# A change to a kernel

A Trainium2 kernel in raw Bass. Each change is traced through the code before it is run; then its result is given, and at the end why.

## The inputs

From the reference program:

~~~python
kernel_name = 'mk_seq_postln_d1_jaxref_r4_f06ab0'
_drawn_inputs = setup_inputs
def setup_inputs(seed: int=0):
    np.random.seed(seed)
    _w = jnp.asarray
    def _L0_attn_setup():
        import jax, jax.numpy as jnp
        import numpy as np
        D_MODEL = 256
        D_STATE = 128
        BATCH = 16
        SEQ = 512
        LN_EPS = 1e-05
        key = jax.random.key(seed)
        ks = jax.random.split(key, 4)
        x = jax.random.normal(ks[0], (BATCH, SEQ, D_MODEL), dtype=jnp.float32)
        A = jax.random.normal(ks[1], (D_STATE, D_STATE), dtype=jnp.float32) * 0.01
        B = jax.random.normal(ks[2], (D_STATE, D_MODEL), dtype=jnp.float32) * 0.01
        C = jax.random.normal(ks[3], (D_MODEL, D_STATE), dtype=jnp.float32) * 0.01
        D = jnp.ones((D_MODEL,), dtype=jnp.float32)
        gamma = jnp.ones((D_MODEL,), dtype=jnp.float32)
        beta = jnp.zeros((D_MODEL,), dtype=jnp.float32)
        return {'x': x, 'A': A, 'B': B, 'C': C, 'D': D, 'gamma': gamma, 'beta': beta}
    _L0_attn_in = _L0_attn_setup()
    def _L0_ffn_setup():
        import jax, jax.numpy as jnp
        import numpy as np
        B, S, H = (2, 1024, 256)
        I = 128
        E = 8
        TOPK = 2
        NGROUP = 2
        TOPK_GROUP = 1
        ROUTED_SCALE = 1.0
        def _silu(x):
            return x * jax.nn.sigmoid(x)
        key = jax.random.key(seed)
        ks = jax.random.split(key, 9)
        def w(k, shape, s=0.05):
            return jax.random.normal(k, shape, dtype=jnp.float32) * s
        return {'hidden_states': jax.random.normal(ks[0], (B, S, H), dtype=jnp.float32), 'router_weight': w(ks[1], (E, H)), 'correction_bias': w(ks[2], (E,)), 'w_gate': w(ks[3], (E, H, I)), 'w_up': w(ks[4], (E, H, I)), 'w_down': w(ks[5], (E, I, H)), 'sw_gate': w(ks[6], (H, I)), 'sw_up': w(ks[7], (H, I)), 'sw_down': w(ks[8], (I, H))}
    _L0_ffn_in = _L0_ffn_setup()
    _d = {'L0_attn_x': _L0_attn_in['x'], 'L0_attn_A': _L0_attn_in['A'], 'L0_attn_B': _L0_attn_in['B'], 'L0_attn_C': _L0_attn_in['C'], 'L0_attn_D': _L0_attn_in['D'], 'L0_attn_gamma': _L0_attn_in['gamma'], 'L0_attn_beta': _L0_attn_in['beta'], 'L0_ffn_router_weight': _L0_ffn_in['router_weight'], 'L0_ffn_correction_bias': _L0_ffn_in['correction_bias'], 'L0_ffn_w_gate': _L0_ffn_in['w_gate'], 'L0_ffn_w_up': _L0_ffn_in['w_up'], 'L0_ffn_w_down': _L0_ffn_in['w_down'], 'L0_ffn_sw_gate': _L0_ffn_in['sw_gate'], 'L0_ffn_sw_up': _L0_ffn_in['sw_up'], 'L0_ffn_sw_down': _L0_ffn_in['sw_down']}
    _x0 = _d['L0_attn_x']
    _d['L0_attn_x'] = jax.random.normal(jax.random.fold_in(jax.random.key(seed), 1), (2, 2048, 256), dtype=_x0.dtype)
    del _x0
    return _d
def setup_inputs(seed=0):
    import zlib
    import numpy as np
    out = dict(_drawn_inputs(seed))
    spreads = {'L0_attn_D': (1.0, 0.2), 'L0_attn_gamma': (1.0, 0.2), 'L0_attn_beta': (0.0, 0.1)}
    factors = {'L0_attn_A': 8.0, 'L0_attn_B': 6.224, 'L0_attn_C': 5.965}
    for name, (base, spread) in spreads.items():
        noise = np.random.default_rng([zlib.crc32(name.encode()), seed]).standard_normal(out[name].shape)
        drawn = base * np.exp(spread * noise) if base else spread * noise
        out[name] = jnp.asarray(drawn.astype(out[name].dtype))
    for name, factor in factors.items():
        out[name] = (out[name] * factor).astype(out[name].dtype)
    return out
~~~

## The kernel

This version passes the check below. Parts that the changes do not touch are left out, as marked.

~~~python
from contextlib import ExitStack
import concourse.bass as bass
from concourse import mybir
ALU = mybir.AluOpType
ACT = mybir.ActivationFunctionType
F32 = mybir.dt.float32
F16 = mybir.dt.float16
I32 = mybir.dt.int32
U32 = mybir.dt.uint32
AX_X = mybir.AxisListType.X
P = 128
LN_EPS = 1e-5
MET = 2.0 ** -20
def ssm_moe_kernel(nc, x, A, B, C, D, gamma, beta, router_weight, correction_bias,
                   w_gate, w_up, w_down, sw_gate, sw_up, sw_down, comb_dram, out):
    NB, S, DM = x.shape
    NS = A.shape[0]
    E, _, I = w_gate.shape
    KT = DM // P
    L = NB * S // P
    NCH = P // NB
    T4 = 4
    G = L // T4
    GT = T4 * P
    E1 = E + 1
    EPG = E // 2
# ... lines 27 to 29 left out
    WTOP = 14
    HTOP = 2.0 ** 15 / (DM * DM * 4)
    CHECKS = ((G - 2, 16), (G - 1, 24))
    PAIRS = [(q * EPG + a, q * EPG + b) for q in range(2) for a in range(EPG) for b in range(a + 1, EPG)]
    NC = len(PAIRS)
    CAP = L * P
    W = 2 * DM + 12
    GATES, IDX = 2 * DM, 2 * DM + E
# ... lines 38 to 54 left out
    PARTS = 8
    assert len(CHECKS) == 2
    def plan():
        seq = []
        def put(*tokens):
            seq.extend(tokens)
        def iterations():
            for i in range(NT + 5):
                def of(name, lag):
# ... lines 64 to 74 left out
        def scan(n=1):
            put(*steps[:n])
            del steps[:n]
        scan(2)
        put(("dm", 0), ("ds", 0), ("dc", 0), ("dl", 0))
        scan(2)
        put(("A", 0), ("M", 0), ("r", 0), ("S", 0), ("b", 0), ("B", 0), ("R", 0))
        scan(T4)
        put(("A", 1), ("X", 0, 0), ("X", 0, 1))
# ... lines 84 to 125 stand in the diff
    PLAN = plan()
    def tile_bank(j):
        return j % 2
    RING = 12
# ... lines 130 to 133 left out
    with ExitStack() as ctx:
        def sb(name, shape, dt=F32):
            return ctx.enter_context(nc.sbuf_tensor(name, shape, dt))
        def sem(name):
# ... lines 138 to 144 stand in the diff
        states = sb("states", [P, L, P])
        run_state = sb("run_state", [P, 2, P])
# ... lines 147 to 149 left out
        met_row = sb("met_row", [P, 1])
        met_one = sb("met_one", [1, 1])
        fits = sb("fits", [1, 1])
        met = sb("met", [1, 1], I32)
# ... lines 154 to 175 left out
        chbias_bc = sb("chbias_bc", [P, E])
        w32 = sb("w32", [P, 2 * E1 * KT * I])
# ... lines 178 to 183 left out
        wpow = sb("wpow", [P, 3])
        wscale = sb("wscale", [P, 3])
# ... lines 186 to 188 left out
        u_inv = sb("u_inv", [P, 1])
        wd16 = sb("wd16", [P, 2, E, DM], F16)
# ... lines 191 to 196 stand in the diff
            return xT[:, half, :, :].rearrange("p l c -> p (l c)")[:, s * W:(s + 1) * W]
        def trows(j):
            half, s = slot_of(j) // (RING // 2), slot_of(j) % (RING // 2)
            assert j % 2 == 0 and s + 1 < RING // 2
            return xT[:, half, :, :].rearrange("p l c -> p (l c)")[:, s * W:(s + 2) * W].rearrange("p (t w) -> p t w", t=2)
        x2T = xT[:, :, :, :].rearrange("p k l c -> p k (l c)")
        def x2cols(g):
            return x2T[:, :, g * GT:(g + 1) * GT].bitcast(F16).rearrange("p k (a t) -> p a k t", a=2)
# ... lines 205 to 207 left out
        st3 = sb("st3", [P, 2, 2, 6])
        mv3 = sb("mv3", [P, 2, 2, 2])
# ... lines 210 to 240 stand in the diff
        tiles_f = sb("tiles_f", [P, 2, NC])
        cum3 = sb("cum3", [P, NC, NC])
# ... lines 243 to 254 left out
        tot = sb("tot", [P, 1])
        sg = sb("sg", [P, 2, 2 * P])
        h = sb("h", [P, 3, 2 * P])
        xTt = sb("xTt", [P, 2, 2 * KT, P], F16)
        tsg = sb("tsg", [P, 2, 2, I])
# ... lines 260 to 266 stand in the diff
        ps_scan = bank[0:2]
        ps_xT, ps_mats = bank[2:6], bank[6:8]
        ps_c, ps_x2, ps_route = bank[2:4], bank[4], bank[5]
# ... lines 270 to 283 left out
        x_in = [sem(f"x_in{i}") for i in range(G)]
        x_rest = sem("x_rest")
        AB_in, Cr_in, D_in, vecs_in = sem("AB_in"), sem("Cr_in"), sem("D_in"), sem("vecs_in")
        w_in = [sem(f"w_in{i}") for i in range(3)]
        const_step, consts = sem("const_step"), sem("consts")
        AB_turned, AB_done, Cr_turned, Cr_done = sem("AB_turned"), sem("AB_done"), sem("Cr_turned"), sem("Cr_done")
        xT_turned, xT_first, xT_done = sem("xT_turned"), sem("xT_first"), sem("xT_done")
        seed_clear, scan_mm, scan_tanh = sem("seed_clear"), sem("scan_mm"), sem("scan_tanh")
        res_done = sem("res_done")
        wmax_part, wmax_turned, wtop_done, wpow_ready = sem("wmax_part"), sem("wmax_turned"), sem("wtop_done"), sem("wpow_ready")
        wstep, w_high, weights_ready = sem("wstep"), sem("w_high"), sem("weights_ready")
        c_done, st1_done, mv1_done, scaled1 = sem("c_done"), sem("st1_done"), sem("mv1_done"), sem("scaled1")
# ... lines 296 to 304 stand in the diff
        up_done, silu_done, h_done, down_done, zbase_done = (
            sem("up_done"), sem("silu_done"), sem("h_done"), sem("down_done"), sem("zbase_done"))
        row_in = [sem(f"row_in{s}") for s in range(RING)]
        out_sent = [sem(f"out_sent{s}") for s in range(RING)]
        tx_turned, tx_kept, tup_done, tsilu_done, th_ready, th_turned, th_kept, ty_done = (
            sem("tx_turned"), sem("tx_kept"), sem("tup_done"), sem("tsilu_done"), sem("th_ready"), sem("th_turned"), sem("th_kept"), sem("ty_done"))
        dmax_ready, dsum_done, dscale_step, dhigh_ready, dlow_ready, th_high = (
            sem("dmax_ready"), sem("dsum_done"), sem("dscale_step"), sem("dhigh_ready"), sem("dlow_ready"), sem("th_high"))
        tgate_step, tw_ready, where_ready, z2_done, st3_done, mv3_done, rstd3_step, rstd3_ready, out_ready = (
            sem("tgate_step"), sem("tw_ready"), sem("where_ready"), sem("z2_done"), sem("st3_done"), sem("mv3_done"), sem("rstd3_step"),
            sem("rstd3_ready"), sem("out_ready"))
        rows_known, diag_ready = sem("rows_known"), sem("diag_ready")
        met_step, met_part, met_turned, met_known = sem("met_step"), sem("met_part"), sem("met_turned"), sem("met_known")
        sl_in, sl_w, sl_tr, sl_cp, fb_mm, fb_tanh, fb_kept = (
            sem("sl_in"), sem("sl_w"), sem("sl_tr"), sem("sl_cp"), sem("fb_mm"), sem("fb_tanh"), sem("fb_kept"))
        sl_pe, sl_act, sl_dve, sl_pool, sl_out = sem("sl_pe"), sem("sl_act"), sem("sl_dve"), sem("sl_pool"), sem("sl_out")
# ... lines 321 to 330 left out
        NVEC = 3
        FIRST = 2
# ... lines 333 to 339 stand in the diff
        sl_s = th_[:, 1, 0, :]
        SL_PE, SL_ACT, SL_DVE, SL_POOL = 4 + 2 * E1, 3 + E1, 41 + 2 * E1, 9
        block = ctx.enter_context(nc.Block())
        @block.sync
        def _(sp):
            def load_x(n):
                parts = [(0, 2, x_in[n]), (2, 4, x_rest)] if n == 0 else [(0, 4, x_in[n])]
                for t0, t1, arrived in parts:
                    part = slice(n * T4 + t0, n * T4 + t1)
                    sp.dma_start(xres[:, part, :], x_dram[:, part, :]).then_inc(arrived, 16)
# ... lines 350 to 409 left out
        def _(pe):
# ... lines 411 to 467 left out
            def project(g):
# ... lines 469 to 471 left out
                for t in range(T4):
                    dst = ps_c[t // 2][:, (t % 2) * DM:(t % 2 + 1) * DM]
                    pe.matmul(dst, states[:, g * T4 + t, :], CT[:, :, :].rearrange("p k d -> p (k d)"),
                              start=True, stop=False, skip_group_check=True)
                    for k in range(KT):
                        last = pe.matmul(dst[:, k * P:(k + 1) * P], xT[:, k, g * T4 + t, :], D_diag[:, k, :],
# ... lines 478 to 480 left out
            def turn_x2(g, half):
# ... lines 482 to 484 left out
                for t in range(2):
                    for a in range(2):
                        for k in range(KT):
                            last = pe.transpose(x2_turn[:, a, k, t * P:(t + 1) * P],
                                                rows16[:, g * T4 + 2 * half + t, a, k * P:(k + 1) * P], ident16[:, :])
                last.then_inc(x2_turned, 1)
            def logits(g):
                pe.wait_ge(x2_kept, 2 * g + 2)
                if g:
                    pe.wait_ge(slots_ready, g)
                else:
                    pe.wait_ge(dscale_step, 1)
                for t in range(T4):
                    n = 0
                    for px, pw in ((0, 0), (0, 1), (1, 0)):
                        for k in range(KT):
                            last = pe.matmul(ps_route[:, t * E:(t + 1) * E], x2cols(g)[:, px, k, t * P:(t + 1) * P],
                                             rw16[:, pw, k, :], start=(n == 0), stop=(n == 3 * KT - 1))
# ... lines 503 to 509 stand in the diff
                pe.matmul(dst, before16[:, :], tiles_.rearrange("p t e -> p (t e)"), start=True, stop=False, skip_group_check=True)
                for d in range(1, T4):
                    pe.matmul(dst[:, d * NC:], ones16[:, :], tiles_[:, 0:T4 - d, :].rearrange("p t e -> p (t e)"),
                              start=False, stop=(d == T4 - 1), skip_group_check=True)
                for t in range(T4):
                    last = pe.matmul(ps_route[:, 128:128 + NC], ones16[:, :], tiles_[:, t, :], start=(t == 0), stop=(t == T4 - 1))
                last.then_inc(ranks_done, 1)
            def up(n):
                if n:
                    pe.wait_ge(h_done, n if n < 3 else n - 1)
                g, half = n // 2, n % 2
                pe.wait_ge(x2_kept, n + 1)
                cols = x2cols(g)[:, :, :, half * 2 * P:(half + 1) * 2 * P]
                for i in range(2):
                    m = 0
                    for k in range(KT):
                        for pw, px in ((0, 0), (0, 1), (1, 0)):
                            last = pe.matmul(ps_gu(n)[:, i * 2 * P:(i + 1) * 2 * P], w16[:, pw, E, k, i, :], cols[:, px, k, :],
# ... lines 528 to 530 left out
            def down(n):
# ... lines 532 to 536 left out
                for t in range(2):
                    last = pe.matmul(ps_y[:, t * DM:(t + 1) * DM], h[:, n % 3, t * P:(t + 1) * P], wd[:, E, :], start=True, stop=True)
# ... lines 539 to 543 left out
            def turn_tile(j):
# ... lines 545 to 550 left out
                for a in range(2):
                    for k in range(KT):
                        last = pe.transpose(ps_tx(j)[:, a, k, :], row[:, a, k * P:(k + 1) * P], ident16[:, :])
# ... lines 554 to 565 left out
            def up_tile(j):
# ... lines 567 to 573 left out
                for r, e in enumerate(pair[j]):
                    m = 0
                    for k in range(KT):
                        for pw, px in ((0, 0), (0, 1), (1, 0)):
                            if r == 0 and m == 3 and j + 1 < NT and j + 1 not in pair:
                                know(j + 1)
                            last = pe.matmul(ps_tu(j)[:, r, :, :].rearrange("p w i -> p (w i)"), xTt[:, j % 2, 2 * px + k, :],
# ... lines 581 to 584 left out
            def turn_h(j):
# ... lines 586 to 592 left out
                for r in range(2):
                    last = pe.transpose(ps_th(j)[:, r * P:(r + 1) * P], th_[:, j % 2, r, :], ident[:, :])
                last.then_inc(th_turned, 1)
            def down_tile(j):
# ... lines 597 to 605 left out
                for r, e in enumerate(pair[j]):
                    for pw, ph in ((0, 0), (0, 1), (1, 0)):
                        last = pe.matmul(ps_ty(j), thT[:, j % 2, ph, r, :], wd16[:, pw, bass.ds(e, 1), :].rearrange("p o d -> p (o d)"),
# ... lines 609 to 611 left out
            for token in PLAN:
# ... lines 613 to 637 left out
                    turn_h(n)
                elif kind == "d":
# ... lines 640 to 646 stand in the diff
            with pe.If(runs_met == 0):
                pe.wait_ge(sl_in, 16 * G)
                for l in range(L):
                    pe.wait_ge(sl_cp, l + 1)
                    for k in range(KT):
                        last = pe.transpose(bank[2][:, k * P:(k + 1) * P], xres[:, l, k * P:(k + 1) * P], ident[:, :])
                    last.then_inc(sl_tr, 1)
# ... lines 654 to 666 left out
                with pe.Fori(0, L) as l:
# ... lines 668 to 670 left out
                    for k in range(KT):
                        last = pe.transpose(bank[3][:, k * P:(k + 1) * P], sl_b[:, k * P:(k + 1) * P], ident[:, :])
                    last.then_inc(sl_pe, 1)
                    pe.wait_ge(sl_act, l * SL_ACT + 2)
                    for k in range(KT):
                        last = pe.matmul(bank[4][:, 0:E], sl_t[:, k * P:(k + 1) * P], rwT[:, k, :],
                                         start=(k == 0), stop=(k == KT - 1))
                    last.then_inc(sl_pe, 1)
                    for e in range(E1):
# ... lines 680 to 683 left out
                        for i, w in enumerate((wg, wu)):
                            for k in range(KT):
                                last = pe.matmul(bank[5][:, i * P:(i + 1) * P], w[:, e, k, :], sl_t[:, k * P:(k + 1) * P],
# ... lines 687 to 693 left out
        def _(act):
            act.wait_ge(seed_clear, 1)
            nc.scalar.activation(act_warm[:, :], seed[:, 0, 0:1], ACT.Silu)
            def step(s, dst):
# ... lines 698 to 712 left out
            def second(g, half):
# ... lines 714 to 718 left out
                act.wait_ge(x2_ready, g * T4 + 2 * half + 2)
                tiles_ = slice(g * T4 + 2 * half, g * T4 + 2 * half + 2)
                nc.scalar.activation(rows16[:, tiles_, 0, :], xskip[:, tiles_, :], ACT.Copy, scale=XS).then_inc(x2_high, 1)
            def keep_x2(g, half):
                act.wait_ge(x2_turned, 2 * g + half + 1)
                nc.scalar.activation(x2cols(g)[:, :, :, half * 2 * P:(half + 1) * 2 * P], x2_turn[:, :, :, :], ACT.Copy
# ... lines 725 to 731 stand in the diff
                if n >= 2:
                    act.wait_ge(h_done, n - 1)
# ... lines 734 to 777 left out
            with act.If(runs_met == 0):
# ... lines 779 to 790 left out
                with act.Fori(0, L) as l:
# ... lines 792 to 794 left out
                    nc.scalar.activation(sl_t, bank[3][:, 0:DM], ACT.Copy).then_inc(sl_act, 1)
                    act.wait_ge(sl_pe, l * SL_PE + 3)
                    nc.scalar.activation(th[:, 0, :], bank[4][:, 0:E], ACT.Tanh, scale=0.5).then_inc(sl_act, 1)
# ... lines 798 to 801 left out
        def _(dve):
            tt, ts = nc.vector.tensor_tensor, nc.vector.tensor_scalar
            stt, reduce = nc.vector.scalar_tensor_tensor, nc.vector.tensor_reduce
            nc.vector.memset(seed[:, :, :], 0.0).then_inc(seed_clear, 1)
            nc.vector.memset(fb_state[:, :, :], 0.0).then_inc(seed_clear, 1)
            nc.vector.memset(pad[:, 0:IDX], 0.0)
# ... lines 808 to 818 stand in the diff
            nc.vector.tensor_copy(AT[:, :], ps_mats[0][:, 0:P])
            nc.vector.tensor_copy(BT[:, :, :].rearrange("p k n -> p (k n)"), ps_mats[0][:, P:(KT + 1) * P]).then_inc(AB_done, 1)
# ... lines 821 to 824 left out
            def greatest(i):
                reduce(wmax[:, i:i + 1], WEIGHTS[i][0].rearrange("p k i -> p (k i)"), AX_X, ALU.max, apply_absolute_value=True).then_inc(wmax_part, 1)
            def scales():
                dve.wait_ge(wmax_turned, 1)
                reduce(wtop[:, 0:1], ps_mats[0][0:3, 0:P], AX_X, ALU.max).then_inc(wtop_done, 1)
                dve.wait_ge(wtop_done, 1)
                ts(wtop[:, 1:2], wtop[:, 0:1], 2.0 ** -60, None, ALU.max).then_inc(wtop_done, 1)
                dve.wait_ge(wtop_done, 2)
                ts(wdiag[:, :], ident[0:3, 0:3], wtop[:, 1:2], None, ALU.mult).then_inc(wtop_done, 1)
                dve.wait_ge(wmax_turned, 2)
                nc.vector.tensor_copy(wpow[:, :], ps_mats[0][:, P:P + 3]).then_inc(wpow_ready, 1)
                dve.wait_ge(wpow_ready, 1)
                ts(wpow[:, :].bitcast(I32), wpow[:, :].bitcast(I32), 0x7F800000, None, ALU.bitwise_and).then_inc(wpow_ready, 1)
                dve.wait_ge(wpow_ready, 2)
                ts(wscale[:, :].bitcast(I32), wpow[:, :].bitcast(I32), -1.0, float((2 * 127 + WTOP) << 23),
                   ALU.mult, ALU.add).then_inc(wstep, 1)
                ts(g_un[:, :], wpow[:, 0:1], UN, None, ALU.mult).then_inc(wstep, 1)
# ... lines 842 to 848 stand in the diff
                dve.wait_ge(w_high, done)
                stt(parts[:, 1, :, :], flat, wscale[:, i:i + 1], parts[:, 0, :, :], ALU.mult, ALU.subtract).then_inc(weights_ready, 1)
# ... lines 851 to 900 left out
            def low(g, half):
                dve.wait_ge(x2_high, 2 * g + half + 1)
# ... lines 903 to 909 stand in the diff
                tt(more[:, 0:T, :], by2[:, :, :, 0], by2[:, :, :, 1], ALU.max)
                then(tt(both[:, 0:T, :], by2[:, :, :, 0], by2[:, :, :, 1], ALU.add))
                more2 = more[:, 0:T, :].rearrange("p t (q a) -> p t q a", a=2)
                both2 = both[:, 0:T, :].rearrange("p t (q a) -> p t q a", a=2)
                tt(top[:, 0:T, :], both2[:, :, :, 0], both2[:, :, :, 1], ALU.max)
                then(tt(across[:, 0:T, :], more2[:, :, :, 0], more2[:, :, :, 1], ALU.add))
                then(tt(top[:, 0:T, :], top[:, 0:T, :], across[:, 0:T, :], ALU.max))
                tt(mask[:, 0:T, 0:1], top[:, 0:T, 0:1], top[:, 0:T, 1:2], ALU.is_ge)
# ... lines 918 to 926 stand in the diff
                    then(nc.vector.max(top8[:, t, :], choice[:, t, :]), wait=(t == T - 1))
                carry()
                for t in range(T):
# ... lines 930 to 956 stand in the diff
                tt(place[:, :, :], ps_route[:, 64:64 + T4 * NC].rearrange("p (t e) -> p t e", t=T4),
                   place0[:, :].unsqueeze(1).to_broadcast([P, T4, NC]), ALU.add).then_inc(slot_step, 1)
                dve.wait_ge(slot_step, g * SLOT_STEPS + 1)
# ... lines 960 to 968 stand in the diff
                def then(ins):
                    nonlocal table_steps
                    table_steps += 1
                    ins.then_inc(table_step, 1)
                    dve.wait_ge(table_step, table_steps)
                def summed(which):
                    tt(cmp4[:, :, 0:J, :], cmp[:, 0:J, :].unsqueeze(1).to_broadcast([P, 2, J, NC]),
                       delta[:, which:which + 2, :].unsqueeze(2).to_broadcast([P, 2, J, NC]), ALU.mult).then_inc(table_step, 1)
                def summing(which):
                    nonlocal table_steps
                    summed(which)
                    table_steps += 1
                    dve.wait_ge(table_step, table_steps)
# ... lines 982 to 988 stand in the diff
                    then(ts(cnt_i[:, 1, :], cnt_i[:, 0, :], 7, None, ALU.arith_shift_right))
                    tt(delta[:, 1, :], limit[:, 1:NC + 1], limit[:, 0:NC], ALU.subtract)
                    then(nc.vector.tensor_copy(tiles_, cnt_i[:, 1, :]))
                    if c:
                        then(tt(tiles_, tiles_, emit[:, 0:NC], ALU.subtract))
                elif part == 1:
# ... lines 995 to 1052 left out
            def add_shared(n):
                tiles_ = slice(2 * n, 2 * n + 2)
                dve.wait_ge(down_done, n + 1)
                tt(xskip[:, tiles_, :], ps_y[:, :].rearrange("p (t d) -> p t d", t=2), xskip[:, tiles_, :], ALU.add
                   ).then_inc(zbase_done, 1)
            def tile_weights(j):
                both_ = trows(j)
                for k in (j, j + 1):
                    dve.wait_ge(row_in[slot_of(k)], 16 * (use_of(k) + 1))
# ... lines 1062 to 1069 stand in the diff
                    dve.wait_ge(th_turned, j - 1)
                dve.wait_ge(tw_ready, j // 2 + 1)
                for r in range(2):
                    stt(th_[:, j % 2, r, :], ps_tu(j)[:, r, 1, :], tw[:, j % 4, r:r + 1], tsg[:, j % 2, r, :], ALU.mult, ALU.mult
# ... lines 1074 to 1078 left out
            def tile_sum(j):
# ... lines 1080 to 1083 left out
                stt(z2, ps_ty(j), y_un[:, 0:1], z2, ALU.mult, ALU.add).then_inc(z2_done, 1)
                if i >= 2:
                    dve.wait_ge(rstd3_ready, i - 1)
                dve.wait_ge(z2_done, j + 1)
                nc.vector.bn_stats(st3[:, i % 2, t, :], z2).then_inc(st3_done, 1)
# ... lines 1089 to 1095 stand in the diff
                if kind == "M":
                    if n == 0:
                        dve.wait_ge(weights_ready, 3)
                    first(n)
                elif kind == "S":
# ... lines 1101 to 1132 left out
                elif kind == "meet":
                    dve.wait_ge(scan_tanh, 2 * L)
                    tt(met_diff[:, :, :], states[:, L - 1, :].rearrange("p (b c) -> p b c", b=NB)[:, :, 0:NCH - 1],
                       seed[:, :, 1:NCH], ALU.subtract).then_inc(met_step, 1)
# ... lines 1137 to 1142 stand in the diff
            reduce(met_one[:, :], ps_c[0][0:1, 0:P], AX_X, ALU.max).then_inc(met_step, 1)
# ... lines 1144 to 1150 stand in the diff
                dve.wait_ge(fb_kept, NCH * L)
                with dve.Fori(0, L) as l:
                    done = 0
                    def then(ins, wait=True):
                        nonlocal done
                        done += 1
                        ins.then_inc(sl_dve, 1)
                        if wait:
                            dve.wait_ge(sl_dve, l * SL_DVE + done)
                    def carry():
# ... lines 1161 to 1204 left out
                    if not isinstance(l, int):
                        dve.wait_ge(sl_dve, l * SL_DVE + done)
# ... lines 1207 to 1210 left out
        def _(pool):
# ... lines 1212 to 1215 left out
            nc.gpsimd.affine_select(out=ident[:, :], in_=ident[:, :], compare_op=ALU.not_equal, fill=1.0, base=0,
                                    pattern=[[-1, P]], channel_multiplier=1).then_inc(consts, 1)
            nc.gpsimd.memset(ones16[:, :], 1.0)
# ... lines 1219 to 1225 stand in the diff
            nc.gpsimd.tensor_copy(ident16[:, :], ident[:, :])
            nc.gpsimd.affine_select(out=lower[:, :, :], in_=lower[:, :, :], compare_op=ALU.is_ge, fill=0.0, base=0,
                                    pattern=[[1, NC], [-1, NC]], channel_multiplier=0)
            nc.gpsimd.affine_select(out=before16[:, :], in_=before16[:, :], compare_op=ALU.is_gt, fill=0.0, base=0,
# ... lines 1230 to 1244 left out
            for k in range(KT):
                last = nc.gpsimd.tensor_scalar(D_diag[:, k, :], ident[:, :], D_col[:, k:k + 1], None, ALU.mult)
# ... lines 1247 to 1252 left out
            def rsqrt(mv_sem, need, moments, scale, step_sem, done, ready, centred=True):
# ... lines 1254 to 1258 left out
                pool.wait_ge(step_sem, done + 1)
                ins = nc.gpsimd.tensor_tensor(scale[:, 1, :], scale[:, 0, :], neghalf[:, 0:n], ALU.pow)
                if not centred:
                    ins.then_inc(ready, 1)
                    return
# ... lines 1264 to 1293 stand in the diff
                nc.gpsimd.indirect_dma_start(out=xs_dram, out_offset=bass.IndirectOffsetOnAxis(ap=slot_i[:, l:l + 1], axis=0),
                                             in_=rows[:, l, :], in_offset=None,
                                             bounds_check=NC * CAP - 1, oob_is_err=False).then_inc(scattered[g], 16)
# ... lines 1297 to 1307 left out
            for token in PLAN:
                kind, n = token[0], token[1]
                if kind == "r":
                    rsqrt(mv1_done, (n + 1) * T4, mv[:, 0, :, :], rstd[:, 0, :, :], rstd_step, steps, rstd1_ready, centred=False)
                    steps += 1
# ... lines 1313 to 1320 stand in the diff
                    tile_rsqrt(n)
                elif kind == "os":
                    send(n)
            pool.wait_ge(met_known, 1)
            runs_met = pool.value_load(met[0:1, 0:1], min_val=0, max_val=1)
            with pool.If(runs_met == 0):
                with pool.Fori(0, L) as l:
                    for k, after in enumerate((4, 10, 31 + 2 * E1 + 2)):
# ... lines 1329 to 1331 left out
                        nc.gpsimd.tensor_tensor(rstd[:, 0, 1, 0:1], rstd[:, 0, 0, 0:1], neghalf[:, 0:1], ALU.pow).then_inc(sl_pool, 1)
# ... lines 1333 to 1354 left out
~~~

## The check

Each version is built for the chip and then run in the instruction-level simulator with its race detector on. The run must end, and the outputs must be finite and agree with the reference within bounds. A version can fail by a data race, a semaphore race, a deadlock, NaN or inf, wrong values, a read of memory that it has not written, or a refusal by the build. The simulator fills memory that was never written with NaN and refuses most reads of bytes that still belong to an earlier tile.

## Change 1, to the kernel above

~~~diff
--- before.py
+++ after.py
@@ -84,42 +84,46 @@
         def period(p):
             g, o = p - 1, p - 2
             n = 2 * g
-            more = p + 1 < G
             put(("M", p), ("r", p))
             if o >= 0:
                 put(("P", o))
             for half in range(2):
-                if more:
-                    scan()
+                scan()
                 put(("Y", g, half), ("T", g, half), ("K", g, half))
             if o >= 0:
                 put(("E", o), *[("V", o, t) for t in range(T4)])
             put(("S", p), ("U", n), ("s", n), ("L", g), ("Q", g), ("U", n + 1), ("s", n + 1))
-            if more:
-                scan()
+            scan()
             put(("b", p), ("H", n), ("W", n), ("B", p), ("R", p), ("Z", n), ("H", n + 1))
-            if more:
-                scan()
+            scan()
             put(("W", n + 1))
-            if more:
-                put(("A", p + 1))
-            else:
-                put(("meet", 0))
-            put(("D", g), ("w", g), ("X", p, 0), ("X", p, 1), ("Z", n + 1))
-        for p in range(1, G):
+            put(("A", p + 1))
+            put(("D", g), ("X", p, 0), ("X", p, 1), ("Z", n + 1))
+        def last_period(p):
+            g, o = p - 1, p - 2
+            n = 2 * g
+            put(("M", p), ("r", p), ("P", o))
+            for half in range(2):
+                put(("Y", g, half), ("T", g, half), ("K", g, half))
+            put(("E", o), *[("V", o, t) for t in range(T4)])
+            put(("S", p), ("U", n), ("s", n), ("L", g), ("Q", g), ("U", n + 1), ("s", n + 1))
+            put(("b", p), ("H", n), ("W", n), ("D", g), ("P", g), ("H", n + 1), ("W", n + 1), ("Z", n), ("E", g), ("Z", n + 1))
+            put(("V", g, 0), ("V", g, 1), ("B", p), ("R", p), ("V", g, 2), ("V", g, 3), ("X", p, 0), ("X", p, 1))
+        for p in range(1, G - 1):
             period(p)
+        last_period(G - 1)
         assert not steps
         put(*[("ld", j) for j in range(NT)])
         g, n = G - 1, 2 * G - 2
-        put(("P", g - 1))
-        for half in range(2):
-            put(("Y", g, half), ("T", g, half), ("K", g, half))
-        put(("E", g - 1), *[("V", g - 1, t) for t in range(T4)])
+        put(*[("N", 0, part) for part in range(5)])
+        put(("Y", g, 0), ("T", g, 0), ("K", g, 0))
+        put(*[("N", 0, part) for part in range(5, PARTS)])
+        put(("Y", g, 1), ("T", g, 1), ("K", g, 1))
         put(("U", n), ("s", n), ("L", g), ("Q", g), ("U", n + 1), ("s", n + 1))
-        put(*[("N", 0, part) for part in range(PARTS)])
-        put(("H", n), ("H", n + 1), ("W", n), ("D", g), ("Z", n), ("W", n + 1), ("w", g))
-        amid = {0: [("P", g)], 1: [("E", g), *[("V", g, t) for t in range(T4)], ("Z", n + 1)]}
+        put(("H", n), ("W", n), ("H", n + 1), ("D", g), ("Z", n), ("W", n + 1), ("meet", 0))
+        amid = {0: [("P", g)], 1: [("E", g), ("Z", n + 1), *[("V", g, t) for t in range(T4)]]}
         amid.update({2 + part: [("N", 1, part)] for part in range(PARTS)})
+        amid[2 + PARTS] = [("least", 0)]
         for i, it in enumerate(iterations()):
             put(*it, *amid.get(i, []))
         return seq
@@ -138,7 +142,7 @@
             return ctx.enter_context(nc.semaphore(name))
         xs_dram = nc.dram_tensor("xs_dram", (NC * CAP + P, W), F32, kind="Internal").ap()
         rows = sb("rows", [P, L, W])
-        xres, xskip = rows[:, :, 0:DM], rows[:, :, DM:2 * DM]
+        xres, xskip, th_rows = rows[:, :, 0:DM], rows[:, :, DM:2 * DM], rows[:, :, GATES:GATES + E]
         rows16 = rows[:, :, :].rearrange("p l w -> p (l w)").bitcast(F16).rearrange("p (l w) -> p l w", l=L)[:, :, 0:2 * DM].rearrange(
             "p l (a d) -> p l a d", a=2)
         xT = sb("xT", [P, KT, L, P])
@@ -191,6 +195,8 @@
         dmax, dpow, dscale, y_un = (sb(n, [P, 1]) for n in ("dmax", "dpow", "dscale", "y_un"))
         ones32 = sb("ones32", [P, P])
         y1 = w32[:, 0:2 * T4 * DM].rearrange("p (a t d) -> p a t d", a=2, t=T4)
+        all_scores = w32[:, 2 * T4 * DM:2 * T4 * DM + L * E].rearrange("p (l e) -> p l e", l=L)
+        all_least = w32[:, 2 * T4 * DM + L * E:2 * T4 * DM + L * (E + NC)].rearrange("p (l c) -> p l c", l=L)
         def trow(j):
             half, s = slot_of(j) // (RING // 2), slot_of(j) % (RING // 2)
             assert (RING // 2) * W <= (G - 1) * GT
@@ -210,31 +216,24 @@
         rstd3 = sb("rstd3", [P, 2, 4, 2])
         neghalf = sb("neghalf", [P, T4])
         eps = sb("eps", [P, T4])
-        th = sb("th", [P, L, E])
+        th = sb("th", [P, 1, E])
         choice = sb("choice", [P, T4, E])
-        more, both = sb("more", [P, T4, E // 2]), sb("both", [P, T4, E // 2])
-        top, across, mask = (sb(n, [P, T4, 2]) for n in ("top", "across", "mask"))
-        top8 = sb("top8", [P, T4, E])
-        idx8 = sb("idx8", [P, T4, E], U32)
+        more, both = sb("more", [P, 1, E // 2]), sb("both", [P, 1, E // 2])
+        top, across, mask = (sb(n, [P, 1, 2]) for n in ("top", "across", "mask"))
+        top8 = sb("top8", [P, 1, E])
+        idx8 = sb("idx8", [P, 1, E], U32)
+        sums, best = sb("sums", [P, T4, NC]), sb("best", [P, T4])
         iota8 = sb("iota8", [P, E])
         iotaj = sb("iotaj", [P, JMAX])
         iotap = sb("iotap", [P, 1])
-        pow2 = sb("pow2", [P, E])
-        codes = sb("codes", [P, NC])
         delta = sb("delta", [P, 4, NC])
         base = sb("base", [P, NC + 1])
         place0 = sb("place0", [P, NC])
         lower = sb("lower", [P, NC, NC])
-        kept = sb("kept", [P, T4, E])
-        coded = sb("coded", [P, T4, E])
-        code = sb("code", [P, T4])
         pick16 = sb("pick16", [P, L, NC], F16)
         place = sb("place", [P, T4, NC])
-        slot = sb("slot", [P, T4])
         slot_i = sb("slot_i", [P, L], I32)
-        negone = sb("negone", [P, T4])
-        score, score2 = sb("score", [P, T4, E]), sb("score2", [P, T4, E])
-        total = sb("total", [P, 2, T4])
+        total = sb("total", [P, 2, 1])
         cnt = sb("cnt", [P, NC])
         cnt_i = sb("cnt_i", [P, 2, NC], I32)
         emit = sb("emit", [P, NC + 1])
@@ -260,7 +259,8 @@
         th_ = sb("th_", [P, 2, 2, I])
         thT = sb("thT", [P, 2, 2, 2, P], F16)
         tgate = sb("tgate", [P, 4, 2, E])
-        tw = sb("tw", [P, 4, 2])
+        tw, tscore, ttotal = sb("tw", [P, 4, 2]), sb("tscore", [P, 4, 2]), sb("ttotal", [P, 4])
+        least = sb("least", [P, 2])
         where = sb("where", [P, NT], I32)
         pick, wide, narrow, gate = sb("pick", [P, 1, TK, E]), sb("wide", [P, 1, TK, E]), sb("narrow", [P, 1, TK]), sb("gate", [P, 1, TK])
         bank = [ctx.enter_context(nc.psum_tensor(f"bank{i}", [P, 512], F32)) for i in range(8)]
@@ -296,9 +296,8 @@
         z1_done, st2_done, mv2_done = sem("z1_done"), sem("st2_done"), sem("mv2_done")
         rstd_step, rstd1_ready, rstd2_ready = sem("rstd_step"), sem("rstd1_ready"), sem("rstd2_ready")
         x2_ready, x2_high, x2_low, x2_turned, x2_kept = sem("x2_ready"), sem("x2_high"), sem("x2_low"), sem("x2_turned"), sem("x2_kept")
-        logits_done, th_done, choice_step, kept_ready = sem("logits_done"), sem("th_done"), sem("choice_step"), sem("kept_ready")
-        ranks_done, slot_step, slots_ready, weigh_step, gates_ready = (
-            sem("ranks_done"), sem("slot_step"), sem("slots_ready"), sem("weigh_step"), sem("gates_ready"))
+        logits_done, th_done, choice_step, picked = sem("logits_done"), sem("th_done"), sem("choice_step"), sem("picked")
+        ranks_done, slot_step, slots_ready, least_step = sem("ranks_done"), sem("slot_step"), sem("slots_ready"), sem("least_step")
         scattered = [sem(f"scattered{g}") for g in range(G)]
         table_step, table_ready, cleared, pad_ready = (
             sem("table_step"), sem("table_ready"), sem("cleared"), sem("pad_ready"))
@@ -333,7 +332,7 @@
         HALVES = 2 * (len(pairs) - FIRST)
         TURN_C_AT, WMAX_AT, WTOP_AT = 17, 20, 23
         UN = 2.0 ** -WTOP / XS
-        CHOICE_STEPS, SLOT_STEPS, WEIGH_STEPS = 13, 3, 7
+        CHOICE_STEPS, SLOT_STEPS, GATE_STEPS = 3, 2, 4
         sl_ab = tsg[:, :, :, :].rearrange("p a r i -> p (a r i)")
         sl_a, sl_b = sl_ab[:, 0:DM], sl_ab[:, DM:2 * DM]
         sl_t = th_[:, 0, :, :].rearrange("p r i -> p (r i)")
@@ -503,7 +502,7 @@
                             n += 1
                 last.then_inc(logits_done, 1)
             def ranks(g):
-                pe.wait_ge(kept_ready, g + 1)
+                pe.wait_ge(picked, g + 1)
                 pe.wait_ge(th_done, g + 1)
                 tiles_ = pick16[:, g * T4:(g + 1) * T4, :]
                 dst = ps_route[:, 64:64 + T4 * NC]
@@ -640,7 +639,7 @@
                     down_tile(n)
                 elif kind == "ds":
                     down_sum()
-            pe.wait_ge(met_part, 1)
+            pe.wait_ge(met_part, 2)
             pe.transpose(ps_c[0][0:1, 0:P], met_row[:, :], ident[:, :]).then_inc(met_turned, 1)
             pe.wait_ge(met_known, 1)
             runs_met = pe.value_load(met[0:1, 0:1], min_val=0, max_val=1)
@@ -725,7 +724,7 @@
                                      ).then_inc(x2_kept, 1)
             def squash(g):
                 act.wait_ge(logits_done, g + 1)
-                nc.scalar.activation(th[:, g * T4:(g + 1) * T4, :], ps_route[:, 0:T4 * E].rearrange("p (t e) -> p t e", t=T4),
+                nc.scalar.activation(th_rows[:, g * T4:(g + 1) * T4, :], ps_route[:, 0:T4 * E].rearrange("p (t e) -> p t e", t=T4),
                                      ACT.Tanh, scale=l_un[:, 0:1]).then_inc(th_done, 1)
             def silu(n):
                 act.wait_ge(up_done, n + 1)
@@ -808,11 +807,8 @@
             nc.vector.memset(pad[:, IDX:IDX + 1], float(FAR)).then_inc(pad_ready, 1)
             nc.vector.memset(pad[:, IDX + 1:W], 0.0).then_inc(pad_ready, 1)
             nc.vector.memset(emit[:, :], 0.0)
-            for e in range(E):
-                nc.vector.memset(pow2[:, e:e + 1], float(2 ** e))
             nexts = PAIRS[1:] + PAIRS[-1:]
             for n in range(NC):
-                nc.vector.memset(codes[:, n:n + 1], float(sum(2 ** e for e in PAIRS[n])))
                 for r in range(2):
                     nc.vector.memset(delta[:, 2 + r, n:n + 1], float(nexts[n][r] - PAIRS[n][r]))
             dve.wait_ge(AB_turned, 1)
@@ -842,7 +838,7 @@
                 ts(u_un[:, :], wpow[:, 1:2], UN, None, ALU.mult).then_inc(wstep, 1)
                 ts(l_un[:, :], wpow[:, 2:3], 0.5 * UN, None, ALU.mult).then_inc(wstep, 1)
                 dve.wait_ge(wstep, 4)
-                ts(u_inv[:, :], wpow[:, 0:1], 1.0 / (HTOP * UN), None, ALU.mult)
+                ts(u_inv[:, :], wscale[:, 0:1], HTOP * UN * 2.0 ** -WTOP, None, ALU.mult)
             def split(i, done):
                 flat, parts = WEIGHTS[i]
                 ts(parts[:, 0, :, :], flat, wscale[:, i:i + 1], None, ALU.mult).then_inc(w_high, 1)
@@ -903,7 +899,7 @@
                 tiles_ = slice(g * T4 + 2 * half, g * T4 + 2 * half + 2)
                 stt(rows16[:, tiles_, 1, :], xskip[:, tiles_, :], XS, rows16[:, tiles_, 0, :],
                     ALU.mult, ALU.subtract).then_inc(x2_low, 1)
-            def ranked(T, logit_th, then):
+            def route(T, logit_th, picks, then, carry):
                 ch = choice[:, 0:T, :]
                 then(stt(ch, logit_th, 0.5, chbias_bc[:, :].unsqueeze(1).to_broadcast([P, T, E]), ALU.mult, ALU.add))
                 by2 = ch.rearrange("p t (q a) -> p t q a", a=2)
@@ -918,9 +914,6 @@
                 then(tt(mask[:, 0:T, 1:2], top[:, 0:T, 0:1], top[:, 0:T, 1:2], ALU.is_lt))
                 by_group = ch.rearrange("p t (q a) -> p t q a", q=2)
                 then(tt(by_group, by_group, mask[:, 0:T, :].unsqueeze(3).to_broadcast([P, T, 2, EPG]), ALU.mult))
-            def route(T, logit_th, picks, then, carry):
-                ranked(T, logit_th, then)
-                ch = choice[:, 0:T, :]
                 then(ts(ch, ch, 0.0, None, ALU.add))
                 carry()
                 for t in range(T):
@@ -930,27 +923,44 @@
                     then(nc.vector.max_index(idx8[:, t, :], top8[:, t, :], choice[:, t, :]), wait=(t == T - 1))
                 then(tt(picks, idx8[:, 0:T, 0:TK].unsqueeze(3).to_broadcast([P, T, TK, E]),
                         iota8[:, :].unsqueeze(1).unsqueeze(1).to_broadcast([P, T, TK, E]), ALU.is_equal))
+            def by_pair(dst, of, T, op):
+                of = of.rearrange("p t (q a) -> p t q a", q=2)
+                dst = dst.rearrange("p t (q c) -> p t q c", q=2)
+                at = 0
+                for a in range(EPG - 1):
+                    n = EPG - 1 - a
+                    last = tt(dst[:, :, :, at:at + n], of[:, :, :, a:a + 1].to_broadcast([P, T, 2, n]), of[:, :, :, a + 1:EPG], op)
+                    at += n
+                return last
             def choose(g):
                 done = 0
-                def then(ins, wait=True):
+                def then(ins):
                     nonlocal done
                     done += 1
                     ins.then_inc(choice_step, 1)
-                    if wait:
-                        dve.wait_ge(choice_step, g * CHOICE_STEPS + done)
+                    dve.wait_ge(choice_step, g * CHOICE_STEPS + done)
                 tiles_ = slice(g * T4, (g + 1) * T4)
                 dve.wait_ge(th_done, g + 1)
-                ranked(T4, th[:, tiles_, :], then)
-                for t in range(T4):
-                    then(nc.vector.max(top8[:, t, :], choice[:, t, :]), wait=(t == T4 - 1))
-                if g:
-                    dve.wait_ge(gates_ready, g)
-                then(tt(kept[:, :, :], choice[:, :, :], top8[:, :, 1:2].to_broadcast([P, T4, E]), ALU.is_ge))
-                then(tt(coded[:, :, :], kept[:, :, :], pow2[:, :].unsqueeze(1).to_broadcast([P, T4, E]), ALU.mult))
-                then(reduce(code[:, :], coded[:, :, :], AX_X, ALU.add))
-                tt(pick16[:, tiles_, :], code[:, :].unsqueeze(2).to_broadcast([P, T4, NC]),
-                   codes[:, :].unsqueeze(1).to_broadcast([P, T4, NC]), ALU.is_equal).then_inc(kept_ready, 1)
+                then(stt(choice[:, :, :], th_rows[:, tiles_, :], 0.5, chbias_bc[:, :].unsqueeze(1).to_broadcast([P, T4, E]),
+                         ALU.mult, ALU.add))
+                then(by_pair(sums[:, :, :], choice[:, :, :], T4, ALU.add))
+                then(reduce(best[:, :], sums[:, :, :], AX_X, ALU.max))
+                tt(pick16[:, tiles_, :], sums[:, :, :], best[:, :].unsqueeze(2).to_broadcast([P, T4, NC]), ALU.is_ge).then_inc(picked, 1)
                 assert done == CHOICE_STEPS, done
+            def least_chosen():
+                done = 0
+                def then(ins):
+                    nonlocal done
+                    done += 1
+                    ins.then_inc(least_step, 1)
+                    dve.wait_ge(least_step, done)
+                then(stt(all_scores, th_rows, 0.5, chbias_bc[:, :].unsqueeze(1).to_broadcast([P, L, E]), ALU.mult, ALU.add))
+                then(by_pair(all_least, all_scores, L, ALU.min))
+                then(tt(all_least, all_least, pick16[:, :, :], ALU.mult))
+                then(reduce(all_scores[:, :, 0], all_least, AX_X, ALU.add))
+                then(reduce(least[:, 0:1], all_scores[:, :, 0], AX_X, ALU.min))
+                then(ts(least[:, 1:2], least[:, 0:1], 0.0, None, ALU.is_le))
+                tt(met_row[:, :], met_row[:, :], least[:, 1:2], ALU.max).then_inc(met_part, 1)
             def slots(g):
                 tiles_ = slice(g * T4, (g + 1) * T4)
                 dve.wait_ge(ranks_done, g + 1)
@@ -960,9 +970,7 @@
                 tt(place0[:, :], ps_route[:, 128:128 + NC], place0[:, :], ALU.add)
                 tt(place[:, :, :], place[:, :, :], pick16[:, tiles_, :], ALU.mult).then_inc(slot_step, 1)
                 dve.wait_ge(slot_step, g * SLOT_STEPS + 2)
-                reduce(slot[:, :], place[:, :, :], AX_X, ALU.add).then_inc(slot_step, 1)
-                dve.wait_ge(slot_step, g * SLOT_STEPS + 3)
-                ts(slot_i[:, tiles_], slot[:, :], float(NC * CAP), None, ALU.add).then_inc(slots_ready, 1)
+                reduce(slot_i[:, tiles_], place[:, :, :], AX_X, ALU.add).then_inc(slots_ready, 1)
             table_steps = 0
             def table(c, part):
                 J, j0, last = CHECKS[c][1], starts[c], c + 1 == len(CHECKS)
@@ -982,7 +990,7 @@
                 tiles_, moved = tiles_f[:, 0, :], tiles_f[:, 1, :]
                 if part == 0:
                     dve.wait_ge(cleared, 32)
-                    then(stt(cnt[:, :], place0[:, :], float(NC * CAP), base[:, 0:NC], ALU.add, ALU.subtract))
+                    then(tt(cnt[:, :], place0[:, :], base[:, 0:NC], ALU.subtract))
                     ts(limit[:, 0:NC], cnt[:, :], -float(P), 0.0, ALU.add, ALU.max)
                     then(ts(cnt_i[:, 0, :], cnt[:, :], float(P - 1 if last else 0), None, ALU.add))
                     tt(limit[:, 0:NC], limit[:, 0:NC], base[:, 0:NC], ALU.add)
@@ -1062,8 +1070,16 @@
                 tt(tgate[:, j % 4:j % 4 + 2, :, :], lookup[:, j:j + 2, :, :],
                    both_[:, :, GATES:GATES + E].unsqueeze(2).to_broadcast([P, 2, 2, E]), ALU.mult).then_inc(tgate_step, 1)
                 tt(where[:, j:j + 2], both_[:, :, IDX], far[:, j:j + 2], ALU.add).then_inc(where_ready, 1)
-                dve.wait_ge(tgate_step, j // 2 + 1)
-                reduce(tw[:, j % 4:j % 4 + 2, :], tgate[:, j % 4:j % 4 + 2, :, :], AX_X, ALU.add).then_inc(tw_ready, 1)
+                step = j // 2 * GATE_STEPS
+                score, total_, two = tscore[:, j % 4:j % 4 + 2, :], ttotal[:, j % 4:j % 4 + 2], tw[:, j % 4:j % 4 + 2, :]
+                dve.wait_ge(tgate_step, step + 1)
+                reduce(score, tgate[:, j % 4:j % 4 + 2, :, :], AX_X, ALU.add).then_inc(tgate_step, 1)
+                dve.wait_ge(tgate_step, step + 2)
+                ts(score, score, 0.5, 0.5, ALU.mult, ALU.add).then_inc(tgate_step, 1)
+                dve.wait_ge(tgate_step, step + 3)
+                stt(total_, score[:, :, 0], 1e-20, score[:, :, 1], ALU.add, ALU.add).then_inc(tgate_step, 1)
+                dve.wait_ge(tgate_step, step + 4)
+                stt(two, score, u_inv[:, 0:1], total_.unsqueeze(2).to_broadcast([P, 2, 2]), ALU.mult, ALU.divide).then_inc(tw_ready, 1)
             def tile_inner(j):
                 dve.wait_ge(tsilu_done, j + 1)
                 if j >= 2:
@@ -1089,7 +1105,7 @@
                 dve.wait_ge(st3_done, j + 1)
                 nc.vector.bn_aggr(mv3[:, i % 2, t, :], st3[:, i % 2, t, :]).then_inc(mv3_done, 1)
             dve.wait_ge(consts, 3)
-            ts(place0[:, :], base[:, 0:NC], -float(NC * CAP), None, ALU.add)
+            nc.vector.tensor_copy(place0[:, :], base[:, 0:NC])
             nc.vector.tensor_copy(limit[:, NC:NC + 1], base[:, NC:NC + 1])
             for token in PLAN:
                 kind, n = token[0], token[1]
@@ -1137,6 +1153,9 @@
                     dve.wait_ge(met_step, 1)
                     reduce(met_row[:, 0:1], met_diff[:, :, :].rearrange("p b c -> p (b c)"), AX_X, ALU.max,
                            apply_absolute_value=True).then_inc(met_part, 1)
+                elif kind == "least":
+                    dve.wait_ge(met_part, 1)
+                    least_chosen()
             reduce(tot[:, :], cnt[:, :], AX_X, ALU.add)
             ts(fits[:, :], cum[0:1, NC - 1:NC], CHECKS[-1][1] + 0.5, None, ALU.is_le)
             dve.wait_ge(met_turned, 1)
@@ -1144,7 +1163,7 @@
             dve.wait_ge(met_step, 2)
             stt(met_one[:, :], met_one[:, :], MET, fits[:, :], ALU.is_le, ALU.mult).then_inc(met_step, 1)
             dve.wait_ge(met_step, 3)
-            stt(met[:, :], tot[0:1, 0:1], L * P - 0.5, met_one[:, :], ALU.is_ge, ALU.mult).then_inc(met_known, 1)
+            stt(met[:, :], tot[0:1, 0:1], float(L * P), met_one[:, :], ALU.is_equal, ALU.mult).then_inc(met_known, 1)
             dve.wait_ge(met_known, 1)
             runs_met = dve.value_load(met[0:1, 0:1], min_val=0, max_val=1)
             with dve.If(runs_met == 0):
@@ -1219,7 +1238,6 @@
             nc.gpsimd.memset(ones[:, :], 1.0)
             nc.gpsimd.memset(ones32[:, :], 1.0)
             nc.gpsimd.memset(eps[:, :], LN_EPS)
-            nc.gpsimd.memset(negone[:, :], -1.0)
             nc.gpsimd.memset(neghalf[:, :], -0.5).then_inc(const_step, 1)
             pool.wait_ge(const_step, 2)
             pool.wait_ge(consts, 1)
@@ -1264,30 +1282,10 @@
                 ins.then_inc(step_sem, 1)
                 pool.wait_ge(step_sem, done + 2)
                 nc.gpsimd.tensor_tensor(scale[:, 3, :], scale[:, 2, :], scale[:, 1, :], ALU.mult).then_inc(ready, 1)
-            def weigh(g):
-                done = g * WEIGH_STEPS
-                def then(ins):
-                    nonlocal done
-                    done += 1
-                    ins.then_inc(weigh_step, 1)
-                    pool.wait_ge(weigh_step, done)
-                tiles_ = slice(g * T4, (g + 1) * T4)
-                sums = score2[:, :, :]
-                pool.wait_ge(kept_ready, g + 1)
-                then(nc.gpsimd.tensor_scalar(score[:, :, :], th[:, tiles_, :], 0.5, 0.5, ALU.mult, ALU.add))
-                then(nc.gpsimd.tensor_tensor(score[:, :, :], score[:, :, :], kept[:, :, :], ALU.mult))
-                then(nc.gpsimd.tensor_tensor(sums[:, :, 0:4], score[:, :, 0:4], score[:, :, 4:8], ALU.add))
-                then(nc.gpsimd.tensor_tensor(sums[:, :, 4:6], sums[:, :, 0:2], sums[:, :, 2:4], ALU.add))
-                then(nc.gpsimd.tensor_tensor(total[:, 0, :], sums[:, :, 4], sums[:, :, 5], ALU.add))
-                then(nc.gpsimd.tensor_scalar(total[:, 1, :], total[:, 0, :], 1e-20, u_inv[:, 0:1], ALU.add, ALU.mult))
-                then(nc.gpsimd.tensor_tensor(total[:, 0, :], total[:, 1, :], negone[:, :], ALU.pow))
-                nc.gpsimd.tensor_tensor(rows[:, tiles_, GATES:GATES + E], score[:, :, :],
-                                        total[:, 0, :].unsqueeze(2).to_broadcast([P, T4, E]), ALU.mult).then_inc(gates_ready, 1)
-                assert done == (g + 1) * WEIGH_STEPS, done
             def scatter(g, t):
                 if t == 0:
                     pool.wait_ge(slots_ready, g + 1)
-                    pool.wait_ge(gates_ready, g + 1)
+                    pool.wait_ge(th_done, g + 1)
                     pool.wait_ge(zbase_done, 2 * g + 2)
                     pool.wait_ge(cleared, 32)
                 l = g * T4 + t
@@ -1313,8 +1311,6 @@
                 elif kind == "R":
                     rsqrt(mv2_done, (n + 1) * T4, mv[:, 1, :, :], rstd[:, 1, :, :], rstd_step, steps, rstd2_ready)
                     steps += 2
-                elif kind == "w":
-                    weigh(n)
                 elif kind == "V":
                     scatter(n, token[2])
                 elif kind == "rr":
~~~

### Trace

1. Diff in order.
 - PLAN: `period` loses its `more` branches. `last_period` is added. `w` tokens are gone, `("N",0,·)` moves ahead of `Y`, `meet` moves, and `("least",0)` is added.
 - Buffers: `th_rows` is a view of `rows` columns GATES..GATES+8. `all_scores` and `all_least` lie in `w32`. `th`, `more`, `both`, `top8`, `idx8` and `total` shrink to T=1. `sums`, `best`, `tscore`, `ttotal` and `least` are new. `pow2`, `codes`, `kept`, `coded`, `code`, `slot`, `negone`, `score` and `score2` go.
 - Semaphores: `kept_ready` becomes `picked`, `gates_ready` and `weigh_step` go, `least_step` is new, and `met_part` now reaches 2. Step constants are 3, 2 and 4.
 - PE: `ranks` waits on `picked`. ACT: `squash` writes `th_rows`.
 - DVE: `u_inv`, `choose`, `least_chosen`, `slots`, table `cnt`, `tile_weights`, the `place0` start and the `met` compare change.
 - Pool: `weigh` is removed and `scatter` waits on `th_done`.

2. Sizes: L = 2·2048/128 = 32, G = 8, E = 8, EPG = 4, NC = 12, W = 524, CAP = 4096. `w32` has 2·9·2·128 = 4608 columns. `y1` takes 0..2048, `all_scores` 2048..2304 and `all_least` 2304..2688, so all fit. SBUF use falls overall.

3. Scan count: `scan(2)`, `scan(2)` and `scan(T4)` make 8, and periods 1..6 with four each make 24, for 32. The old text scanned only when p+1<8, the same six periods. `assert not steps` holds if the left-out list has L entries.

4. Can `last_period` (p=7, g=6, n=12) block?
 - `up(12)` waits for `h_done` 11 and `up(13)` for 12, both from H10 and H11 of earlier periods.
 - PE order is U12, L6, U13, W12, P6, W13. DVE order is H12, D6, H13, Z12, E6, Z13.
 - `logits(6)` wants `slots_ready` 6, which the sixth slots call gives, planned in front if P or E is that call. The dispatch is left out.
 - `ranks(6)` wants `picked` 7 and `th_done` 7; they come from L6, Q6 and D6.
 - If `down(13)` waits for Z12 on the shared `ps_y`, DVE reaches Z12 after H13, which needs U13 and its silu. Z12 itself needs W12. There is no cycle.
 - Pool V6 wants `zbase_done` 14. Z13 precedes it in the plan, and DVE meets nothing before Z13 that is planned on Pool after V6. R7 comes after B7.

5. Tail: `up(14)` wants `h_done` 13 and `up(15)` wants 14; H12 and H13 precede both. W14, H15, D7, Z14, W15 keep Z14 ahead of W15. Z15 is in `amid[1]`, and V7 waits for `zbase_done` 16. Index 10 = 2+PARTS exists in `range(NT + 5)` for an NT that covers the 24-tile check. N1 occupies 2..9.

6. Does the early N0 see the right counts? `CHECKS[0]` is G-2 = 6, so groups 0..6. P6 and E6 precede N0, and P7 stands in `amid[0]` after it. `place0` is right, and DVE runs in order.

7. Does the early N0 let row loads overwrite live `xT`? The ring covers 6·524 = 3144 columns of each half, below 7·512 = 3584, so only x2 groups 0..6. N0 follows Z13 on DVE, and Z13 waits for `down_done` 14. PE finishes matmuls in program order, so U12, U13 and L6 are over. U14 and L7 read from column 3584 up. The load's own waits are left out; the state behind N0 is safe.

8. `choose`: three `then` calls (stt, last of `by_pair`, reduce) match CHOICE_STEPS 3. In `by_pair` for a=0, at=0, n=3; a=1, at=3, n=2; a=2, at=5, n=1. That is 6 per group in the order of PAIRS. Only the third op increments, and DVE is a strict FIFO, so its completion covers the others. The greatest pair sum within a group equals the better group's top-two sum, so `is_ge` against `best` picks one pair unless there is a tie. A tie gives `tot` above 4096, and `is_equal` then takes the fallback.

9. Fp16 `pick16` is 0/1. `ranks` reads it after `picked` g+1. In the next group logits wait for `slots_ready`. The `place0` add reads bank 5 ahead of the product that increments `slot_step` to 2, which is waited on. Two increments match SLOT_STEPS. No conflict with PE or with squash arises on that bank.

10. Slots: `place0` starts at `base` without the -NC·CAP offset, and the +NC·CAP at the end is gone as well. With one pick the sum is base+rank, at most 49151, exact in fp32. `cnt` = `place0 - base` agrees.

11. `reduce(slot_i[:, tiles_], ..., ALU.add)` now writes I32 directly. Is this refused as low-precision accumulation? VectorE computes in FP32 internally by the Trainium skill's VectorE page, so the integer result is right. Whether the builder objects to an int32 output of an add-reduce is not settled by the Trainium skill or by any printed line. It stays as a real risk.

12. `th_rows`: ACT writes 4·8 columns per group. DVE waits for `th_done` g+1 and so does Pool before the scatter DMA reads the row. Those bytes have no other printed writer now that `weigh` is gone. `least_chosen` reads groups 0..7 after D7's wait for 8.

13. Gate arithmetic: `wscale` is 2^14/wpow, so the new `u_inv` = HTOP·UN/wpow. The old weight was score/(total·wpow/(HTOP·UN)), the same value. `wstep` 4 is waited before `wscale` is read. `u_inv` is now read on DVE only, and a later `weights_ready` wait stands between. `tile_weights` increments `tgate_step` 1, 2, 3, 4 and then `tw_ready`; j=2 starts at 4, and the count matches GATE_STEPS. Shapes: `score` [P,2,2], `total_` [P,2] broadcast to [P,2,2].

14. Padding rows have a gate field of 0: score 0.5, total 1, so a finite weight instead of 0. Their x is zero and their index is FAR, so no valid row receives them. An unused tile also gives total 1, never division by zero.

15. `least_chosen`: `met_part` 1 from meet is waited on, then six stepped ops with waits, and the last raises it to 2. PE's transpose waits for 2. Selected scores are near 0.5 plus a 0.05-scale bias, so `least` > 0 and the flag is 0. `w32` beyond column 2048 was last read by the weight split, before `weights_ready` 3. Other overlays of it are left out. `met_step` values stay 1, 2, 3.

16. Removed names (`negone`, `score`, `kept`) have no printed remaining use. In the fallback `route` runs with T=1, matching the shrunken tiles; its call and `total` use lie in left-out lines.

17. Weighing: no certain fault appears. The riskiest new access is the row load over `xT` allowed by the early N0, closed by `dve.wait_ge(down_done, n + 1)` in Z13. The int32 add-reduce is the chief residual risk, a build refusal; after it come unseen waits in the new plan. A pass is forecast.

Verdict before the run: it passes the check (chance of passing: 72 in 100).

### Result

The version was refused by the build.

~~~text
ValueError: Not accumulating in float32! This might be a precision bug. Fix or silence `with nc.allow_low_precision(reason=...):`
  line 1348, in kernel: ssm_moe_kernel(nc, *args)
  line 800, in ssm_moe_kernel: @block.vector
  line 1128, in _: slots(n)
  line 973, in slots: reduce(slot_i[:, tiles_], place[:, :, :], AX_X, ALU.add).then_inc(slots_ready, 1)
~~~

## Trying a fix

Step 11 found it: line 973 in `slots` add-reduces into `slot_i`, an I32 buffer, hence "Not accumulating in float32!". The sum needs an F32 destination and a waited conversion, so `slot` returns with a third `slot_step` increment. No other printed add-reduce ends in integers.

~~~diff
--- before.py
+++ after.py
@@ -233,4 +233,5 @@
         pick16 = sb("pick16", [P, L, NC], F16)
         place = sb("place", [P, T4, NC])
+        slot = sb("slot", [P, T4])
         slot_i = sb("slot_i", [P, L], I32)
         total = sb("total", [P, 2, 1])
@@ -333,5 +334,5 @@
         TURN_C_AT, WMAX_AT, WTOP_AT = 17, 20, 23
         UN = 2.0 ** -WTOP / XS
-        CHOICE_STEPS, SLOT_STEPS, GATE_STEPS = 3, 2, 4
+        CHOICE_STEPS, SLOT_STEPS, GATE_STEPS = 3, 3, 4
         sl_ab = tsg[:, :, :, :].rearrange("p a r i -> p (a r i)")
         sl_a, sl_b = sl_ab[:, 0:DM], sl_ab[:, DM:2 * DM]
@@ -971,5 +972,7 @@
                 tt(place[:, :, :], place[:, :, :], pick16[:, tiles_, :], ALU.mult).then_inc(slot_step, 1)
                 dve.wait_ge(slot_step, g * SLOT_STEPS + 2)
-                reduce(slot_i[:, tiles_], place[:, :, :], AX_X, ALU.add).then_inc(slots_ready, 1)
+                reduce(slot[:, :], place[:, :, :], AX_X, ALU.add).then_inc(slot_step, 1)
+                dve.wait_ge(slot_step, g * SLOT_STEPS + 3)
+                nc.vector.tensor_copy(slot_i[:, tiles_], slot[:, :]).then_inc(slots_ready, 1)
             table_steps = 0
             def table(c, part):
~~~

The reduce now accumulates in F32, and the copy converts whole numbers of at most 49151 exactly. Three increments per group match SLOT_STEPS 3, so the waits at +1, +2 and +3 hold in every group. `slot` costs four F32 columns, less than the change freed. The build stopped here, so later faults may be hidden: the broadcast divide in `tile_weights`, overlays of `w32`, or waits in the new plan. A pass is more likely than not. Chance of passing: 77 in 100.

The patched version was refused by the build.

~~~text
DOES NOT COMPILE: (TensorScalarPtr: I-8336)Source Kernel "kernel:"File "kernel.py",line 1085 [INTERNAL_ERROR] [NCC_IXCG864] ISA check failed
 6# 0x0000559F7D82459B in bin/walrus_driver
[cut]
~~~

### A second try, on top of the first

The int32 refusal is gone; a second fault that it hid now shows. Counting the hunks, and the three lines the first patch added before `tile_weights`, line 1085 is the `stt` writing `two`. NCC_IXCG864 says only that this TensorScalarPtr failed an ISA check. The change wrote it with `u_inv` as pointer scalar, a trailing broadcast of `total_` and `ALU.divide`. Other printed `stt` calls pass pointer scalars with multiply, add or subtract, but none divides, so the divide is the likely cause; the trailing broadcast inside `stt` is also unique. The repair must give score times `u_inv` over total in accepted forms: a VectorE reciprocal of `total_`, a `tt` multiply with the broadcast, then a `ts` multiply by `u_inv`. Two more waited increments make GATE_STEPS 6. No other printed line divides.

~~~diff
--- before.py
+++ after.py
@@ -334,5 +334,5 @@
         TURN_C_AT, WMAX_AT, WTOP_AT = 17, 20, 23
         UN = 2.0 ** -WTOP / XS
-        CHOICE_STEPS, SLOT_STEPS, GATE_STEPS = 3, 3, 4
+        CHOICE_STEPS, SLOT_STEPS, GATE_STEPS = 3, 3, 6
         sl_ab = tsg[:, :, :, :].rearrange("p a r i -> p (a r i)")
         sl_a, sl_b = sl_ab[:, 0:DM], sl_ab[:, DM:2 * DM]
@@ -1083,5 +1083,9 @@
                 stt(total_, score[:, :, 0], 1e-20, score[:, :, 1], ALU.add, ALU.add).then_inc(tgate_step, 1)
                 dve.wait_ge(tgate_step, step + 4)
-                stt(two, score, u_inv[:, 0:1], total_.unsqueeze(2).to_broadcast([P, 2, 2]), ALU.mult, ALU.divide).then_inc(tw_ready, 1)
+                nc.vector.reciprocal(total_, total_).then_inc(tgate_step, 1)
+                dve.wait_ge(tgate_step, step + 5)
+                tt(score, score, total_.unsqueeze(2).to_broadcast([P, 2, 2]), ALU.mult).then_inc(tgate_step, 1)
+                dve.wait_ge(tgate_step, step + 6)
+                ts(two, score, u_inv[:, 0:1], None, ALU.mult).then_inc(tw_ready, 1)
             def tile_inner(j):
                 dve.wait_ge(tsilu_done, j + 1)
~~~

The refused form is gone whether its divide or its broadcast offended. Each pair of tiles raises `tgate_step` six times, matching GATE_STEPS 6, and `tw_ready` still rises once. A tile without picks has total 1, so the reciprocal is finite. Rounding changes slightly. A left-out wait on `tgate_step` would now count wrongly, and the new plan, the `w32` overlay and the scatter order have not yet been simulated; they hold most of the remaining risk. Chance of passing: 77 in 100.

The patched version passed the check.

The run shows that both refusals are gone and that the new plan and counts pass the check; the patched version was not run on a chip. The patch cures both faults for the check, at the price of the direct sum into `slot_i` and the fused weighting. Divide and trailing broadcast left together, so neither is proven guilty. "at most 49151" holds only for one pick per row; a tie sums two slots. Folding `u_inv` into the reciprocal before the broadcast would be another place.

## Why change 1 failed

For the first fault, the rule comes from the builder's own message: it refuses an add reduction whose destination is not float32, unless the line stands under `nc.allow_low_precision(reason=...)`. So the float32 destination of the first try is one way past the refusal, not the only one. Before the change the reduction ended in float32 `slot`, and only the elementwise `ts` that added NC·CAP wrote int32. The sum itself did not need rescuing: VectorE computes in FP32, which the Trainium skill's VectorE page calls exact below 2^24.

The second fault is of another kind. The kernel language traced the fused instruction without complaint, and the back end then rejected its encoding. The rule the run supports is that an operation being named in `ALU`, and the shapes being right, does not make every combination inside one `scalar_tensor_tensor` legal. The refused one joined a pointer scalar, a divide and a trailing broadcast; the accepted ones split it into a reciprocal, a `tt` and a `ts`. Before the change no printed VectorE line divided: Pool took the inverse with `ALU.pow` and `negone`, and the product with the broadcast was a plain multiply.

On a chip. The build refuses this version, so no program exists and nothing reaches a chip.

The trace in hindsight. Step 11 stood on the very line, asked the right question and left it open; step 17 then forecast a pass all the same. It had argued that the integer result is right, which answers a different question from whether the builder accepts the destination. The diff held the hint: the removed pair wrote I32 only by an elementwise `ts`, and in the printed lines `cnt_i` too is written only by `ts`.

Step 13 recounted the gate arithmetic and the shapes but never asked whether the fused `stt` could be encoded, though its `ALU.divide` was new among the printed lines. So the trace missed one fault wholly and ranked the other too low.

Step 8 is also too short. It sends a tie to the fallback through `is_equal`, but `table` consumes the inflated `cnt` before `met` is known; no run shown isolates that case.

To carry over. When a change merges a float32 add reduction with the conversion that followed it, check the dtype of the new destination: this builder refuses an add reduction into int32 even where every sum is exactly representable, unless `nc.allow_low_precision` is given with a reason. When it fuses arithmetic into a form no printed line has used, ask also whether the back end can encode it.
